# A change to a kernel

A Trainium2 kernel in raw Bass. Each change is traced through the code before it is run; then its result is given, and at the end why.

## The inputs

The reference program's inputs, by name, type and shape:

~~~text
x: float32 [64, 64, 256]
ctx_2048: float32 [64, 64, 256]
L0_attn_Wq: float32 [192, 256]
L0_attn_Wk: float32 [192, 256]
L0_attn_Wv: float32 [384, 256]
L0_attn_Wb: float32 [6, 256]
L0_attn_Wa: float32 [6, 256]
L0_attn_A_log: float32 [6]
L0_attn_dt_bias: float32 [6]
L0_attn_conv_wq: float32 [192, 4]
L0_attn_conv_wk: float32 [192, 4]
L0_attn_conv_wv: float32 [384, 4]
L0_attn_Wg: float32 [384, 256]
L0_attn_norm_w: float32 [64]
L0_attn_Wo: float32 [256, 384]
L0_xattn_w_in: float32 [192, 64]
L0_xattn_b_in: float32 [192]
L0_xattn_w_out: float32 [64, 64]
L0_xattn_b_out: float32 [64]
L0_xattn_w_ct: float32 [64, 64]
L0_xattn_b_ct: float32 [64]
L0_ffn_gate_weight: float32 [128, 256]
L0_ffn_gate_up_proj: float32 [48, 192, 256]
L0_ffn_down_proj: float32 [48, 256, 96]
L0_ffn_old_to_new: int32 [128]
~~~

## The kernel

This version passes the check below. Parts that the changes do not touch are left out, as marked.

~~~python
from contextlib import ExitStack
import numpy as np
import concourse.bass as bass
from concourse import mybir
F32 = mybir.dt.float32
BF16 = mybir.dt.bfloat16
I32 = mybir.dt.int32
ALU = mybir.AluOpType
ACT = mybir.ActivationFunctionType
AX = mybir.AxisListType
P = 128
TOKENS, HID = 4096, 256
TILES = TOKENS // P
T = 64
# ... lines 15 to 22 left out
def after(eng, sem, n):
    if not isinstance(n, int) or n > 0:
        eng.wait_ge(sem, n)
def delta_rule(nc, X, dram, sems):
    with ExitStack() as ctx:
        def sb(name, shape, dt=F32):
            return ctx.enter_context(nc.sbuf_tensor(name, shape, dt))
        def bank(name):
            return ctx.enter_context(nc.psum_tensor(name, [P, 512], F32))
        def sem(name):
            sems.append(nc.alloc_semaphore(name))
            return sems[-1]
        ident = sb("a_ident", [P, P])
# ... lines 36 to 49 left out
        st = sb("a_st", [P, 6])
        mv = sb("a_mv", [P, 2])
        lv = sb("a_lv", [P, 1])
        rstd = sb("a_rstd", [P, 1])
# ... lines 54 to 107 left out
        stats = sem("a_stats")
        rstd_s = sem("a_rstd")
# ... lines 110 to 186 left out
        def run_tiles(eng, both):
            with eng.Fori(0, TILES // 2 - 1) as t:
                both(2 * t, 0, True, True)
                both(2 * t + 1, 1, True, True)
            both(TILES - 2, 0, True, False)
            both(TILES - 1, 1, False, False)
# ... lines 193 to 381 left out
        def _(act):
            act.wait_ge(loaded, 16 * N_LOADS)
            nc.scalar.activation(ea[:, :], alog[:, :], ACT.Exp).then_inc(decay_e, 1)
            def A(i, p=0):
                def norm_rstd():
                    act.wait_ge(stats, 2 * (i + 1))
                    after(act, xn_s, i)
                    nc.scalar.activation(lv[:, :], mv[:, 1:2], ACT.Ln, bias=eps_ln[:, :]).then_inc(rstd_s, 1)
                    act.wait_ge(rstd_s, 2 * i + 1)
                    nc.scalar.activation(rstd[:, :], lv[:, :], ACT.Exp, scale=-0.5).then_inc(rstd_s, 1)
                def x_copy():
                    act.wait_ge(xt_mm, i + 1)
                    after(act, gate_mm, i)
                    nc.scalar.copy(xT[:, :, :].rearrange("p c t -> p (c t)"), a0[:, 0:HID]).then_inc(xt_s, 1)
# ... lines 396 to 402 left out
                def gate_tanh():
                    act.wait_ge(gate_mm, i + 1)
                    after(act, spl, 3 * i)
                    nc.scalar.activation(tg[:, :], a0[:, 0:VD + HEADS], ACT.Tanh, scale=0.5).then_inc(gate_th, 1)
                def conv_tanh():
                    act.wait_ge(conv, 4 * NCH * (i + 1))
                    after(act, silu_s, i)
                    nc.scalar.activation(th[:, :], y[:, :, :, :].rearrange("p c b t -> p (c b t)"), ACT.Tanh,
                                         scale=0.5).then_inc(tanh_s, 1)
# ... lines 412 to 416 left out
                def softplus():
                    act.wait_ge(spl, 3 * i + 2)
                    nc.scalar.activation(ez[:, :], az[:, :], ACT.Exp, scale=-1.0).then_inc(ez_s, 1)
                    act.wait_ge(ez_s, 2 * i + 1)
                    nc.scalar.activation(lz[:, :], ez[:, :], ACT.Ln, bias=1.0).then_inc(ez_s, 1)
                def inv_norms():
                    act.wait_ge(ss_mm, i + 1)
                    after(act, qk_s, i)
                    nc.scalar.activation(rl[:, :], a1[:, :], ACT.Ln, bias=eps_l2[:, :]).then_inc(rs_s, 1)
                    act.wait_ge(rs_s, 2 * i + 1)
                    nc.scalar.activation(rs[:, :], rl[:, :], ACT.Exp, scale=-0.5).then_inc(rs_s, 1)
                def v_copy():
# ... lines 429 to 431 left out
                    nc.scalar.copy(V[p][:, :], a1[:, 0:VD]).then_inc(v_s, 1)
                def decay():
                    for f in range(2):
                        act.wait_ge(d_mm[f], i + 1)
                        after(act, Eb_s[f], i)
                        nc.scalar.activation(E[:, f, :, :].rearrange("p h t -> p (h t)"), (a0, a1)[f][:, 0:H3],
                                             ACT.Exp).then_inc(E_s[f], 1)
                return (norm_rstd, x_copy), z_copy, gate_tanh, conv_tanh, softplus, squares, inv_norms, v_copy, decay
            def B(i, p):
# ... lines 441 to 463 left out
                def pv_copy():
                    for f in range(2):
                        act.wait_ge(Pv_mm[f], i + 1)
                        nc.scalar.copy(Pv[:, f, 0:3, :], diag(bA, f)[:, :, 0:DV]).then_inc(Pv_s[f], 1)
# ... lines 468 to 472 left out
                def o_rms():
                    act.wait_ge(oss_s, i + 1)
                    nc.scalar.activation(orl[:, :, :], oss[:, :, :], ACT.Ln, scale=1.0 / DV,
                                         bias=eps_rms[:, :]).then_inc(orr_s, 1)
                    act.wait_ge(orr_s, 2 * i + 1)
                    after(act, o1_s[1], i)
                    nc.scalar.activation(orr[:, :, :], orl[:, :, :], ACT.Exp, scale=-0.5).then_inc(orr_s, 1)
                def o_copy():
                    act.wait_ge(oT_mm, i + 1)
                    nc.scalar.copy(oT[:, :], bA[0][:, 0:VD]).then_inc(oT_s, 1)
# ... lines 483 to 533 left out
        def _(dve):
# ... lines 535 to 543 left out
            nc.vector.tensor_scalar(nega[:, :], ea[:, :], -1.0, None, ALU.mult).then_inc(decay_c, 1)
            nc.vector.tensor_scalar(nwh[:, :], nwh[:, :], 0.5, None, ALU.mult).then_inc(zeroed, 1)
            dve.wait_ge(zeroed, 8)
            dve.wait_ge(decay_c, 1)
            def A(i, p=0):
                xi = X[:, i, :] if isinstance(i, int) else X[:, bass.ds(i, 1), :].rearrange("p n d -> p (n d)")
                def norm():
                    after(dve, rstd_s, 2 * i)
                    nc.vector.bn_stats(st[:, :], xi).then_inc(stats, 1)
                    dve.wait_ge(stats, 2 * i + 1)
                    dve.sem_inc(held, 1)
                    nc.vector.bn_aggr(mv[:, :], st[:, :]).then_inc(stats, 1)
                def normalise():
                    dve.wait_ge(rstd_s, 2 * (i + 1))
                    after(dve, xt_mm, i)
                    nc.vector.tensor_scalar(xn[:, :], xi, mv[:, 0:1], rstd[:, 0:1], ALU.subtract, ALU.mult
                                            ).then_inc(xn_s, 1)
                def convolve(j, part):
# ... lines 562 to 565 left out
                    for c in range(4) if part == 0 else range(4, NCH):
                        if j == 0:
                            nc.vector.tensor_scalar(y[:, c, :, :], zp[:, c, :, 3:3 + T], cw[:, c, 3:4], None,
                                                    ALU.mult).then_inc(conv, 1)
                        else:
                            dve.wait_ge(conv, 4 * NCH * i + (j - 1) * NCH + c + 1)
                            nc.vector.scalar_tensor_tensor(out=y[:, c, :, :], in0=zp[:, c, :, 3 - j:3 - j + T],
                                                           scalar=cw[:, c, 3 - j:4 - j], in1=y[:, c, :, :],
                                                           op0=ALU.mult, op1=ALU.add).then_inc(conv, 1)
                def gates():
                    dve.wait_ge(gate_th, i + 1)
                    after(dve, gw_s, i)
                    nc.vector.scalar_tensor_tensor(out=gs[:, :], in0=tg[:, 0:VD], scalar=1.0, in1=a0[:, 0:VD],
                                                   op0=ALU.add, op1=ALU.mult).then_inc(gs_s, 1)
# ... lines 580 to 586 left out
                    nc.vector.scalar_tensor_tensor(out=az[:, :], in0=zz[:, :], scalar=-1.0, in1=zz[:, :],
                                                   op0=ALU.mult, op1=ALU.max).then_inc(spl, 1)
                def softplus():
# ... lines 590 to 593 left out
                    nc.vector.tensor_tensor(g[p][:, :], sp_[:, :], nega[:, :], ALU.mult).then_inc(g_s, 1)
                def silus():
# ... lines 596 to 598 left out
                    nc.vector.scalar_tensor_tensor(out=sy[:, :], in0=th[:, :], scalar=1.0,
                                                   in1=y[:, :, :, :].rearrange("p c b t -> p (c b t)"),
                                                   op0=ALU.add, op1=ALU.mult).then_inc(silu_s, 1)
                def norm_qk():
# ... lines 603 to 606 left out
                    nc.vector.tensor_tensor(qk[p][:, :, :].rearrange("p c t -> p (c t)"), sy[:, 0:QKC * P], rs[:, :],
                                            ALU.mult).then_inc(qk_s, 1)
                def k_heads():
# ... lines 610 to 613 left out
                    for h in range(HEADS):
                        nc.vector.tensor_scalar(kM[:, h, :], qk[p][:, 2 + h // 3, :], hmask[:, h % 3:h % 3 + 1], None,
                                                ALU.mult).then_inc(kM_s, 1)
                return (norm, normalise), convolve, gates, softplus, silus, norm_qk, k_heads
            def B(i, p):
                xi = X[:, i, :] if isinstance(i, int) else X[:, bass.ds(i, 1), :].rearrange("p n d -> p (n d)")
                def weigh():
                    for f in range(2):
                        dve.wait_ge(kk_mm[f], i + 1)
                        dve.wait_ge(EA_s[f], i + 1)
                        after(dve, LM_s[f], (LEVELS - 1) * i)
                        nc.vector.tensor_tensor(LT[:, f, :, :].rearrange("p h t -> p (h t)"), bA[f][:, 0:H3],
                                                EA[:, f, :, :].rearrange("p h t -> p (h t)"), ALU.mult
                                                ).then_inc(LT_s[f], 1)
                        dve.wait_ge(LT_s[f], i + 1)
                        after(dve, XU_mm[f], NL * i)
                        after(dve, U_mm[f], i)
                        nc.vector.tensor_tensor(LM[:, 0, f, :, :], LT[:, f, :, :],
                                                level[:, 0:1, :].to_broadcast([P, 3, P]), ALU.mult
                                                ).then_inc(L0_s[f], 1)
                        dve.wait_ge(L0_s[f], i + 1)
                        nc.vector.tensor_tensor(Xi[:, f, :, :], ident3, LM[:, 0, f, :, :], ALU.subtract
                                                ).then_inc(X1_s[f], 1)
                    for f in range(2):
                        dve.wait_ge(qk_mm[f], i + 1)
                        after(dve, O_mm[f], i)
                        nc.vector.tensor_tensor(AT[:, f, :, :].rearrange("p h t -> p (h t)"), bB[f][:, 0:H3],
                                                EA[:, f, :, :].rearrange("p h t -> p (h t)"), ALU.mult
                                                ).then_inc(AT_s[f], 1)
# ... lines 643 to 679 left out
                def o_norm():
                    for f in range(2):
# ... lines 682 to 684 left out
                        m = nc.vector.tensor_tensor(o1[:, f, :, :],
                                                    bP[f][:, 0:H3].rearrange("p (h d) -> p h d", d=P)[:, :, 0:DV],
                                                    orr[:, f, :].unsqueeze(2).to_broadcast([P, 3, DV]), ALU.mult)
# ... lines 688 to 692 left out
                    nc.vector.tensor_tensor(o2[:, :], o1[:, :, :, :].rearrange("p f h d -> p (f h d)"), gw[p][:, :],
                                            ALU.mult).then_inc(o2_s, 1)
                def add():
                    dve.wait_ge(out_mm, i + 1)
                    nc.vector.tensor_tensor(xi, xi, bB[0][:, 0:HID], ALU.add).then_inc(x_s, 1)
                return weigh, level_u, u_sub, o_sums, o_norm, add
            (norm, normalise), convolve, gates, softplus, silus, norm_qk, k_heads = A(0)
            norm()
            normalise()
# ... lines 702 to 711 left out
            def both(i, p, ahead, further):
                weigh, level_u, u_sub, o_sums, o_norm, add = B(i, p)
                if ahead:
                    _, convolve, gates, softplus, silus, norm_qk, k_heads = A(i + 1, 1 - p)
                weigh()
# ... lines 717 to 741 left out
            run_tiles(dve, both)
        @block.gpsimd
        def _(pool):
            pool.wait_ge(loaded, 16 * N_LOADS)
            pool.wait_ge(zeroed, 8)
            def gate_weight(i, p):
                pool.wait_ge(gs_s, i + 1)
                after(pool, o2_s, i - 1)
                nc.gpsimd.tensor_tensor(gw[p][:, :], gs[:, :], nwh[:, :], ALU.mult).then_inc(gw_s, 1)
            def decays(i, p):
                pool.wait_ge(g_s, i + 1)
                for f in range(2):
                    after(pool, d_mm[f], i)
                    nc.gpsimd.tensor_tensor(rD[:, f, :, :], upto[:, :].unsqueeze(1).to_broadcast([P, 3, P]),
                                            g[p][:, 3 * f:3 * f + 3].unsqueeze(2).to_broadcast([P, 3, P]), ALU.mult
                                            ).then_inc(rD_s[f], 1)
            def weights(i, p):
                for f in range(2):
                    pool.wait_ge(E_s[f], i + 1)
                    after(pool, EA_s[f], i)
                    nc.gpsimd.tensor_tensor(Eb[:, f, :, :], E[:, f, :, :],
                                            beta[p][:, 3 * f:3 * f + 3].unsqueeze(2).to_broadcast([P, 3, P]),
                                            ALU.mult).then_inc(Eb_s[f], 1)
# ... lines 765 to 767 left out
                    nc.gpsimd.tensor_tensor(EA[:, f, :, :], Eb[:, f, :, :],
                                            upto[:, :].unsqueeze(1).to_broadcast([P, 3, P]), ALU.mult
                                            ).then_inc(EA_s[f], 1)
            def levels(i, p):
                for l in range(1, LEVELS):
                    for f in range(2):
                        pool.wait_ge(LT_s[f], i + 1)
                        after(pool, Pv_mm[f], i)
                        nc.gpsimd.tensor_tensor(LM[:, l, f, :, :], LT[:, f, :, :],
                                                level[:, l:l + 1, :].to_broadcast([P, 3, P]), ALU.mult
# ... lines 778 to 787 left out
            run_tiles(pool, both)
# ... lines 789 to 802 left out
def banded_attention(nc, X, dram, sems):
    with ExitStack() as ctx:
        def sb(name, shape, dt=F32):
            return ctx.enter_context(nc.sbuf_tensor(name, shape, dt))
        def bank(name, dt=F32):
            return ctx.enter_context(nc.psum_tensor(name, [P, 2048 // (4 if dt == F32 else 2)], dt))
        def sem(name):
            sems.append(nc.alloc_semaphore(name))
            return sems[-1]
        UNITS = 2 * TILES
# ... lines 813 to 819 left out
        identb = sb("b_identb", [P, P], BF16)
# ... lines 821 to 832 left out
        ctxs = [sb(f"b_ctx{p}", [P, HID]) for p in range(2)]
        eps = sb("b_eps", [P, 1])
        st = sb("b_st", [P, 6])
        mv = sb("b_mv", [P, 2])
        lv = sb("b_lv", [P, 1])
        rstd = sb("b_rstd", [P, 1])
        xn = sb("b_xn", [P, HID])
# ... lines 840 to 856 left out
        yr = sb("b_yr", [P, HID])
        yy = sb("b_yy", [P, HID])
# ... lines 859 to 871 left out
        stats = sem("b_stats")
        rstd_s = sem("b_rstd")
# ... lines 874 to 903 left out
        def run_slots(slot):
            for k in range(4):
                slot(0, k)
            with slot.engine.Fori(1, UNITS // 4 - 1) as t:
# ... lines 908 to 915 left out
        def has_tile(t, k, ahead):
            return not isinstance(t, int) or 2 * t + k // 2 + ahead < TILES
        @block.sync
        def _(sp):
# ... lines 920 to 926 left out
            def stack(i, p, half):
# ... lines 928 to 932 left out
                sp.wait_ge(put[p], 16 * (half + 1))
# ... lines 934 to 941 left out
            def load_ctx(i, p):
                rows = dram["ctx"][i] if isinstance(i, int) else \
                    dram["ctx"][bass.ds(i, 1)].rearrange("n p d -> (n p) d")
# ... lines 945 to 968 left out
        def _(pe):
# ... lines 970 to 986 left out
            def maximum(u, b, p, n):
# ... lines 988 to 990 left out
                nc.tensor.matmul(o[:, 0:2 * SPAN].rearrange("p (h k) -> p h k", h=2), identb[:, :],
# ... lines 992 to 999 left out
            def turn_max(u):
                pe.wait_ge(np_s, 5 * (u + 1))
                after(pe, mt_s, u)
                for c in range(2):
                    m = nc.tensor.transpose(m2h[0:3 * NH, c * P:(c + 1) * P],
                                            NPt[:, c, :, :].rearrange("p j h -> p (j h)"), identb[:, :])
                m.then_inc(mt_mm, 1)
            def score(u, b, p, n):
# ... lines 1008 to 1010 left out
                nc.tensor.matmul(o[:, 0:2 * SPAN].rearrange("p (h k) -> p h k", h=2), identb[:, :],
# ... lines 1012 to 1019 left out
            def weigh(u, b, p, n):
                hp, kt = n // 2, n % 2
                pe.wait_ge(exp_s, SUB * u + n + 1)
                if n == 0:
                    after(pe, o_s, u)
                for h in range(2):
                    g = 2 * hp + h
                    r, c = 32 * (g % 4), (g // 4) * KEYS + kt * T
                    m = nc.tensor.matmul(bO[r:r + 32, c:c + SPAN], VA[p][:, kt, b * NH + g, :],
                                         PT[n % 4][:, h, :], start=(kt == 0), stop=(kt == 1),
                                         skip_group_check=True, tile_position=(0, r))
                m.then_inc(pv_mm, 1)
# ... lines 1032 to 1043 left out
            def slot(t, k):
                u, i, b, p = 4 * t + k, 2 * t + k // 2, k % 2, k // 2
                first = is_first(t, k)
                for n in range(SUB + 2):
# ... lines 1048 to 1050 left out
                    if n == 2 and not first:
                        if b == 0:
                            pe.wait_ge(r0_s, 2 * (i + 2) if has_tile(t, k, 1) else 2 * TILES)
# ... lines 1054 to 1062 left out
                    if n == 7 and not first:
                        if b == 0:
                            pe.wait_ge(v_s, i + 2 if has_tile(t, k, 1) else TILES)
# ... lines 1066 to 1080 left out
                    if n >= 2:
                        weigh(u, b, p, n - 2)
# ... lines 1083 to 1097 left out
            combine(TILES - 1)
        @block.scalar
        def _(act):
# ... lines 1101 to 1103 left out
            def norm(i):
                act.wait_ge(stats, 2 * (i + 1))
                nc.scalar.activation(lv[:, :], mv[:, 1:2], ACT.Ln, bias=eps[:, :]).then_inc(rstd_s, 1)
                act.wait_ge(rstd_s, 2 * i + 1)
                nc.scalar.activation(rstd[:, :], lv[:, :], ACT.Exp, scale=-0.5).then_inc(rstd_s, 1)
            def part(i, j):
                src, ready = ((r0, r0_s), (r1, r1_s), (r2, r2_s))[j]
                act.wait_ge(ready, (2 if j == 0 else 1) * (i + 1))
                nc.scalar.copy(parts[:, :, j, :], src[:, :].rearrange("p (w t) -> p w t", w=2)).then_inc(part_s[j], 1)
            def exps(u, n):
                act.wait_ge(s_mm, SUB * u + n + 1)
                after(act, pv_mm, SUB * u + n - 3)
                nc.scalar.activation(PT[n % 4][:, :, :].rearrange("p h t -> p (h t)"), bS[n % 2][:, 0:2 * SPAN],
                                     ACT.Exp).then_inc(exp_s, 1)
            def inverse_sums(u):
                act.wait_ge(den_mm, u + 1)
                after(act, on_s, u)
                nc.scalar.activation(lD[:, :], m0[:, :], ACT.Ln).then_inc(ln_s, 1)
                act.wait_ge(ln_s, 2 * u + 1)
                nc.scalar.activation(rDn[:, :], lD[:, :], ACT.Exp, scale=-1.0).then_inc(ln_s, 1)
            def relu(u, b, i):
                act.wait_ge(out_mm, u + 1)
                after(act, y_s, i)
                nc.scalar.activation(yr[b * T:(b + 1) * T, :], m1[b * T:(b + 1) * T, 0:KEYS], ACT.Relu,
                                     bias=bo[b * T:(b + 1) * T, :]).then_inc(relu_s, 1)
            def turned(u):
                act.wait_ge(mt_mm, u + 1)
                nc.scalar.copy(MT[:, :], m2h[0:3 * NH, 0:KEYS]).then_inc(mt_s, 1)
            def slot(t, k):
                u, i, b, p = 4 * t + k, 2 * t + k // 2, k % 2, k // 2
                first = is_first(t, k)
                for n in range(SUB):
                    if n == 7 and not first:
                        relu(u - 1, 1 - b, i - 1 if b == 0 else i)
                    exps(u, n)
# ... lines 1139 to 1148 left out
                if b == 0 and has_tile(t, k, 2):
                    norm(i + 2)
                if b == 1 and has_tile(t, k, 2):
                    part(i + 2, 1)
            norm(0)
            for j in range(3):
                part(0, j)
            norm(1)
# ... lines 1157 to 1163 left out
            relu(UNITS - 1, 1, TILES - 1)
        @block.vector
        def _(dve):
# ... lines 1167 to 1171 left out
            nc.vector.memset(eps[:, :], LN_EPS).then_inc(zeroed, 1)
            dve.wait_ge(loaded, 16 * 13)
            nc.vector.tensor_copy(identb[:, :], ident32[:, :]).then_inc(zeroed, 1)
            nc.vector.tensor_copy(band[:, :, :], band32[:, :, :]).then_inc(zeroed, 1)
            dve.wait_ge(zeroed, ZEROED)
            def tile_of(i):
                return X[:, i, :] if isinstance(i, int) else X[:, bass.ds(i, 1), :].rearrange("p n d -> p (n d)")
            def norm(i):
                nc.vector.bn_stats(st[:, :], tile_of(i)).then_inc(stats, 1)
                dve.wait_ge(stats, 2 * i + 1)
                dve.sem_inc(held, 1)
                nc.vector.bn_aggr(mv[:, :], st[:, :]).then_inc(stats, 1)
            def normalise(i):
                dve.wait_ge(rstd_s, 2 * (i + 1))
                after(dve, v_mm, i)
                nc.vector.tensor_scalar(xn[:, :], tile_of(i), mv[:, 0:1], rstd[:, 0:1], ALU.subtract, ALU.mult
                                        ).then_inc(xn_s, 1)
            def take_qk(i):
# ... lines 1190 to 1192 left out
                nc.vector.tensor_scalar(r0[:, 0:KEYS], m0[:, 0:KEYS], bq[:, 0:1], float(D8) ** -0.5,
                                        ALU.add, ALU.mult).then_inc(r0_s, 1)
# ... lines 1195 to 1215 left out
            def divide(u):
                dve.wait_ge(ln_s, 2 * (u + 1))
                after(dve, out_mm, u)
                nc.vector.tensor_tensor(On[:, :], Os[:, :], rDn[:, :], ALU.mult).then_inc(on_s, 1)
            def add(i):
                dve.wait_ge(ct_mm, i + 1)
                nc.vector.scalar_tensor_tensor(out=tile_of(i), in0=m2[:, 0:KEYS], scalar=bct[:, 0:1], in1=tile_of(i),
                                               op0=ALU.add, op1=ALU.add).then_inc(x_s, 1)
            def slot(t, k):
# ... lines 1225 to 1238 left out
                if b == 0 and has_tile(t, k, 2):
                    norm(i + 2)
# ... lines 1241 to 1243 left out
                if b == 0 and has_tile(t, k, 2):
                    normalise(i + 2)
            norm(0)
            normalise(0)
            take_qk(0)
            take_v(0, 0)
            norm(1)
            normalise(1)
# ... lines 1252 to 1257 left out
            add(TILES - 1)
        @block.gpsimd
        def _(pool):
# ... lines 1261 to 1263 left out
            def rest(i, j):
# ... lines 1265 to 1286 left out
            def times_ctx(i, p, half):
                pool.wait_ge(relu_s, 2 * (i + 1))
                pool.wait_ge(ctx_ld[p], 16 * (half + 1))
                after(pool, ct_mm, i)
                nc.gpsimd.tensor_tensor(yy[:, :], yr[:, :], ctxs[p][:, :], ALU.mult).then_inc(y_s, 1)
            def slot(t, k):
# ... lines 1293 to 1295 left out
                if b == 1 and has_tile(t, k, 2):
                    rest(i + 2, 0)
                    rest(i + 2, 1)
                if b == 0 and (not isinstance(t, int) or i >= 1):
                    times_ctx(i - 1, 1 - p, t - 1 + p)
            rest(0, 0)
            rest(0, 1)
            split_max(0)
            rest(1, 0)
            rest(1, 1)
            slot.engine = pool
            run_slots(slot)
            times_ctx(TILES - 1, 1, TILES // 2 - 1)
def attention_constants():
# ... lines 1310 to 1312 left out
    for half in range(2):
        query, key = half * P + r, half * 64 + c
        masks.append(np.where(np.abs(query - key) <= 64, 0.0, -1e30))
# ... lines 1316 to 1321 left out
def experts(nc, X, dram, sems, out):
    with ExitStack() as ctx:
        def sb(name, shape, dt=F32):
            return ctx.enter_context(nc.sbuf_tensor(name, shape, dt))
        def bank(name, dt=F32):
            return ctx.enter_context(nc.psum_tensor(name, [P, 512], dt))
        def sem(name):
            sems.append(nc.alloc_semaphore(name))
            return sems[-1]
        OLD, NEW, TOPK, CAP, INTER = 128, 48, 8, 96, 96
        ROW = HID + NEW
        HALF = TOKENS // 2
# ... lines 1334 to 1339 stand in the diff
        ramp = sb("e_ramp", [P, HALF])
        slotno = sb("e_slotno", [NEW, CAP])
        o2n = sb("e_o2n", [P, 1], I32)
        o2nf = sb("e_o2nf", [P, 1])
        perm = sb("e_perm", [P, NEW])
        gate = sb("e_gate", [P, HID])
# ... lines 1346 to 1366 stand in the diff
        first2 = sb("e_first2", [NEW, CAP])
        none = sb("e_none", [NEW, CAP])
        idf = sb("e_idf", [NEW, CAP])
        index = sb("e_index", [CAP, NEW], I32)
        gi = [sb(f"e_gi{k}", [CAP, 1], I32) for k in range(RING)]
        si = [sb(f"e_si{k}", [CAP, 1], I32) for k in range(2)]
        G = [sb(f"e_G{k}", [CAP, ROW]) for k in range(RING)]
        wgu = [sb(f"e_wgu{k}", [P, 2, 2 * INTER]) for k in range(RING)]
        wdn = [sb(f"e_wdn{k}", [INTER, HID]) for k in range(RING)]
# ... lines 1376 to 1378 left out
        Y = [sb(f"e_Y{p}", [CAP, HID]) for p in range(2)]
        bT = [bank(f"e_bT{p}") for p in range(2)]
        bL = [bank(f"e_bL{p}") for p in range(2)]
        bC = [bank(f"e_bC{p}") for p in range(2)]
        bD = [bank(f"e_bD{p}") for p in range(2)]
        rows = nc.dram_tensor("e_rows", [TOKENS + CAP, ROW], F32, kind="Internal").ap()
        acc = nc.dram_tensor("e_acc", [TOKENS + CAP, HID], F32, kind="Internal").ap()
# ... lines 1386 to 1390 left out
        stats = sem("e_stats")
        rstd_s = sem("e_rstd")
        h_s = sem("e_h")
        hT_mm = sem("e_hT_mm")
        hT_s = sem("e_hT")
        l_mm = sem("e_l_mm")
        lg_s = sem("e_lg")
        top_s = sem("e_top")
        rest_s = sem("e_rest")
        chosen_s = sem("e_chosen")
        ntop_s = sem("e_ntop")
        ex_s = sem("e_ex")
        em_s = sem("e_em")
        ei_s = sem("e_ei")
# ... lines 1405 to 1411 stand in the diff
        pick2 = sem("e_pick2")
        idf_s = sem("e_idf")
        id_mm = sem("e_id_mm")
        id_s = sem("e_id")
        gi_s = sem("e_gi")
        si_s = sem("e_si")
        fetched = [sem(f"e_fetched{k}") for k in range(RING)]
        w_ld = [sem(f"e_w_ld{k}") for k in range(RING)]
# ... lines 1420 to 1429 left out
        def tile_of(i):
            return X[:, i, :] if isinstance(i, int) else X[:, bass.ds(i, 1), :].rearrange("p n d -> p (n d)")
        @block.sync
        def _(sp):
            for dst, src in ((ident, "c_ident"), (names, "c_names"), (ramp, "c_ramp"), (slotno, "c_slotno"),
                             (gate, "w_gate"), (o2n, "old_to_new")):
                sp.dma_start(dst[:, :], dram[src]).then_inc(loaded, 16)
            for part in range(2):
                n = TILES // 2
# ... lines 1439 to 1442 left out
            sp.dma_start(acc[TOKENS:TOKENS + CAP, :], zrow[:, 0:HID]).then_inc(pad_out, 16)
            def load_weights(e, k):
                src_gu = dram["w_gu"][e] if isinstance(e, int) else \
                    dram["w_gu"][bass.ds(e, 1)].rearrange("n p c m -> (n p) c m")
                src_dn = dram["w_dn"][e] if isinstance(e, int) else \
                    dram["w_dn"][bass.ds(e, 1)].rearrange("n p m -> (n p) m")
                after(sp, dn_mm, e - RING + 1)
                sp.sem_inc(held, 1)
                sp.dma_start(wgu[k][:, :, :], src_gu).then_inc(w_ld[k], 16)
                sp.dma_start(wdn[k][:, :], src_dn).then_inc(w_ld[k], 16)
# ... lines 1453 to 1463 stand in the diff
                    load_weights(RING * t + k, k)
            sp.wait_ge(added, 16 * NEW)
            sp.dma_start(out, acc[0:TOKENS, :]).then_inc(final, 16)
# ... lines 1467 to 1486 stand in the diff
            pe.wait_ge(consts, 5)
            for c in range(2):
                m = nc.tensor.matmul(bT[0][:, c * NEW:(c + 1) * NEW], gate[:, c * P:(c + 1) * P], perm[:, :],
# ... lines 1490 to 1527 stand in the diff
            def expert(e, k, t):
                p = k % 2
                pe.wait_ge(fetched[k], 16 * (t + 1))
                after(pe, gt_s, e - 1)
                for c in range(2):
                    m = nc.tensor.transpose(bT[p][:, c * CAP:(c + 1) * CAP], G[k][:, c * P:(c + 1) * P],
                                            ident[0:CAP, 0:CAP])
                m.then_inc(gt_mm, 1)
            def expert_up(e, k, t):
# ... lines 1537 to 1540 left out
                for s in range(2):
                    for c in range(2):
                        m = nc.tensor.matmul(bL[p][0:INTER, s * CAP:(s + 1) * CAP],
# ... lines 1544 to 1546 left out
            def expert_down(e, k):
# ... lines 1548 to 1550 left out
                nc.tensor.matmul(bD[p][0:CAP, 0:HID], act_[p][:, :], wdn[k][:, :], start=True, stop=True
# ... lines 1552 to 1557 left out
                    expert_down(e, k)
            experts_of(0)
            with pe.Fori(1, NEW // RING) as t:
                experts_of(t)
        @block.scalar
        def _(act):
            nc.scalar.preload_act_table_set("natural_log_exp_and_others")
            act.wait_ge(loaded, 16 * 6)
# ... lines 1566 to 1584 stand in the diff
                after(act, gu_mm, e - 1)
                nc.scalar.copy(GT[p][:, :, :].rearrange("p c t -> p (c t)"), bT[p][:, 0:2 * CAP]).then_inc(gt_s, 1)
            def silu(e, k):
                p = k % 2
                act.wait_ge(gu_mm, e + 1)
                after(act, act_s, e - 1)
                nc.scalar.activation(sg[p][:, :], bL[p][0:INTER, 0:CAP], ACT.Silu).then_inc(sg_s, 1)
            def experts_of(t):
# ... lines 1593 to 1596 left out
            with act.Fori(1, NEW // RING) as t:
                experts_of(t)
        @block.vector
        def _(dve):
            nc.vector.memset(eps[:, :], LN_EPS).then_inc(consts, 1)
            nc.vector.memset(queue[:, :], 0.0).then_inc(consts, 1)
            nc.vector.memset(zrow[:, :], 0.0).then_inc(consts, 1)
            dve.wait_ge(loaded, 16 * 6)
            nc.vector.tensor_copy(identb[:, :], ident[:, :]).then_inc(consts, 1)
            nc.vector.tensor_copy(o2nf[:, :], o2n[:, :]).then_inc(pick, 1)
# ... lines 1607 to 1671 stand in the diff
                    dve.wait_ge(queue_s, TILES)
                nc.vector.max(first1[0:112, r * TOPK:(r + 1) * TOPK], queue[0:112, :]).then_inc(pick, 1)
                dve.wait_ge(pick, 2 + 2 * r)
                nc.vector.match_replace(out=queue[0:112, :], in_to_replace=first1[0:112, r * TOPK:(r + 1) * TOPK],
                                        in_values=queue[0:112, :], imm_value=-1.0).then_inc(pick, 1)
            dve.wait_ge(pick, 1 + 2 * ROUNDS)
            nc.vector.tensor_scalar(none[:, :], first1[0:NEW, :], 0.0, float(HALF), ALU.is_gt, ALU.mult
                                    ).then_inc(pick2, 1)
            nc.vector.tensor_copy(both2[:, CAP:2 * CAP], first1[64:64 + NEW, :]).then_inc(pick2, 1)
            dve.wait_ge(pick2, 2)
            nc.vector.tensor_tensor(both2[:, 0:CAP], first1[0:NEW, :], none[:, :], ALU.add).then_inc(pick2, 1)
            for r in range(ROUNDS):
                dve.wait_ge(pick2, 3 + 2 * r)
                nc.vector.max(first2[:, r * TOPK:(r + 1) * TOPK], both2[:, :]).then_inc(pick2, 1)
                dve.wait_ge(pick2, 4 + 2 * r)
                nc.vector.match_replace(out=both2[:, :], in_to_replace=first2[:, r * TOPK:(r + 1) * TOPK],
                                        in_values=both2[:, :], imm_value=-1.0).then_inc(pick2, 1)
# ... lines 1689 to 1691 left out
            nc.vector.tensor_tensor(none[:, :], none[:, :], slotno[:, :], ALU.mult).then_inc(idf_s, 1)
# ... lines 1693 to 1696 left out
            nc.vector.tensor_copy(index[:, :], bT[0][0:CAP, 0:NEW]).then_inc(id_s, 1)
            def gated(e, k):
# ... lines 1699 to 1701 left out
                nc.vector.tensor_tensor(act_[p][:, :], sg[p][:, :], bL[p][0:INTER, CAP:2 * CAP], ALU.mult
                                        ).then_inc(act_s, 1)
            def weighted(e, k):
# ... lines 1705 to 1707 left out
                nc.vector.tensor_scalar(Y[p][:, :], bD[p][0:CAP, 0:HID], G[k][:, bass.ds(e + HID, 1)], None,
                                        ALU.mult).then_inc(y_s, 1)
            def experts_of(t):
                for k in range(RING):
                    gated(RING * t + k, k)
                    weighted(RING * t + k, k)
            experts_of(0)
            with dve.Fori(1, NEW // RING) as t:
                experts_of(t)
# ... lines 1717 to 1724 stand in the diff
                after(pool, y_s, e - RING + 1)
                pool.sem_inc(held, 1)
                nc.gpsimd.tensor_copy(gi[k][:, :], index[:, bass.ds(e, 1)]).then_inc(gi_s, 1)
                pool.wait_ge(gi_s, e + 1)
                pool.sem_inc(held, 1)
                nc.gpsimd.indirect_dma_start(G[k][:, :], None, rows, bass.IndirectOffsetOnAxis(ap=gi[k][:, :], axis=0)
                                             ).then_inc(fetched[k], 16)
            def scatter(e, p):
                after(pool, added, 16 * e)
                pool.sem_inc(held, 1)
                nc.gpsimd.tensor_copy(si[p][:, :], index[:, bass.ds(e, 1)]).then_inc(si_s, 1)
# ... lines 1736 to 1738 left out
                nc.gpsimd.indirect_dma_start(acc, bass.IndirectOffsetOnAxis(ap=si[p][:, :], axis=0), Y[p][:, :], None,
# ... lines 1740 to 1745 left out
            with pool.Fori(1, NEW // RING - 1) as t:
# ... lines 1747 to 1749 left out
            for k in range(RING):
                e = NEW - RING + k
                if e + RING - 1 < NEW:
# ... lines 1753 to 1761 left out
def build(nc, dram, out):
    with nc.sbuf_tensor("x_residual", [P, TILES, HID], F32) as X:
# ... lines 1764 to 1768 left out
def laid_out(v):
# ... lines 1770 to 1791 left out
    return {
        "x": np.ascontiguousarray(v["x"].reshape(TOKENS, HID)),
        "w_qkv": np.ascontiguousarray(chunks(v["L0_attn_Wq"], v["L0_attn_Wk"], v["L0_attn_Wv"])
                                      .reshape(NCH * P, HID).T),
# ... lines 1796 to 1801 left out
        "ctx": np.ascontiguousarray(v["ctx_2048"].reshape(TILES, P, HID)),
# ... lines 1803 to 1816 left out
def kernel(**inputs):
# ... lines 1818 to 1826 left out
    out = nc.dram_tensor("out_dram", (TOKENS, HID), F32, kind="ExternalOutput").ap()
# ... lines 1828 to 1830 left out
~~~

## The check

Each version is built for the chip and then run in the instruction-level simulator with its race detector on. The run must end, and the outputs must be finite and agree with the reference within bounds. A version can fail by a data race, a semaphore race, a deadlock, NaN or inf, wrong values, a read of memory that it has not written, or a refusal by the build. The simulator fills memory that was never written with NaN and refuses most reads of bytes that still belong to an earlier tile.

## Change 1, to the kernel above

~~~diff
--- before.py
+++ after.py
@@ -1334,6 +1334,7 @@
         HT = TILES // 2
         ROUNDS = CAP // TOPK
         RING = 4
+        BUFS = 4
         ident = sb("e_ident", [P, P])
         identb = sb("e_identb", [P, P], BF16)
         names = sb("e_names", [P, NEW])
@@ -1346,21 +1347,21 @@
         gT = sb("e_gT", [P, 2, NEW])
         eps = sb("e_eps", [P, 1])
         zrow = sb("e_zrow", [CAP, ROW])
-        st = [sb(f"e_st{p}", [P, 6]) for p in range(2)]
-        mv = [sb(f"e_mv{p}", [P, 2]) for p in range(2)]
-        lv = [sb(f"e_lv{p}", [P, 1]) for p in range(2)]
-        rstd = [sb(f"e_rstd{p}", [P, 1]) for p in range(2)]
-        hw = [sb(f"e_hw{p}", [P, ROW]) for p in range(2)]
+        st = [sb(f"e_st{p}", [P, 6]) for p in range(BUFS)]
+        mv = [sb(f"e_mv{p}", [P, 2]) for p in range(BUFS)]
+        lv = [sb(f"e_lv{p}", [P, 1]) for p in range(BUFS)]
+        rstd = [sb(f"e_rstd{p}", [P, 1]) for p in range(BUFS)]
+        hw = [sb(f"e_hw{p}", [P, ROW]) for p in range(BUFS)]
         hT = [sb(f"e_hT{p}", [P, 2, P]) for p in range(2)]
-        lg = [sb(f"e_lg{p}", [P, NEW]) for p in range(2)]
-        top = [sb(f"e_top{p}", [P, TOPK]) for p in range(2)]
-        rest = [sb(f"e_rest{p}", [P, NEW]) for p in range(2)]
-        chosen = [sb(f"e_chosen{p}", [P, NEW], BF16) for p in range(2)]
-        ntop = [sb(f"e_ntop{p}", [P, 1]) for p in range(2)]
-        ex = [sb(f"e_ex{p}", [P, NEW]) for p in range(2)]
-        em = [sb(f"e_em{p}", [P, NEW]) for p in range(2)]
-        es = [sb(f"e_es{p}", [P, 1]) for p in range(2)]
-        ei = [sb(f"e_ei{p}", [P, 1]) for p in range(2)]
+        lg = [sb(f"e_lg{p}", [P, NEW]) for p in range(BUFS)]
+        top = [sb(f"e_top{p}", [P, TOPK]) for p in range(BUFS)]
+        rest = [sb(f"e_rest{p}", [P, NEW]) for p in range(BUFS)]
+        chosen = [sb(f"e_chosen{p}", [P, NEW], BF16) for p in range(BUFS)]
+        ntop = [sb(f"e_ntop{p}", [P, 1]) for p in range(BUFS)]
+        ex = [sb(f"e_ex{p}", [P, NEW]) for p in range(BUFS)]
+        em = [sb(f"e_em{p}", [P, NEW]) for p in range(BUFS)]
+        es = [sb(f"e_es{p}", [P, 1]) for p in range(BUFS)]
+        ei = [sb(f"e_ei{p}", [P, 1]) for p in range(BUFS)]
         queue = sb("e_queue", [P, HALF])
         first1 = sb("e_first1", [P, CAP])
         both2 = sb("e_both2", [NEW, 2 * CAP])
@@ -1405,7 +1406,7 @@
         w_s = sem("e_w")
         c_mm = sem("e_c_mm")
         queue_s = sem("e_queue")
-        rows_out = [sem(f"e_rows_out{p}") for p in range(2)]
+        rows_out = [sem(f"e_rows_out{p}") for p in range(BUFS)]
         acc_out = sem("e_acc_out")
         pad_out = sem("e_pad_out")
         pick = sem("e_pick")
@@ -1453,11 +1454,11 @@
             for e in range(RING):
                 load_weights(e, e)
             rows_t = rows[0:TOKENS, :].rearrange("(n p) d -> n p d", p=P)
-            with sp.Fori(0, TILES // 2) as t:
-                for p in range(2):
-                    sp.wait_ge(w_s, 2 * t + p + 1)
+            with sp.Fori(0, TILES // BUFS) as t:
+                for p in range(BUFS):
+                    sp.wait_ge(w_s, BUFS * t + p + 1)
                     sp.sem_inc(held, 1)
-                    sp.dma_start(rows_t[bass.ds(2 * t + p, 1)].rearrange("n p d -> (n p) d"), hw[p][:, :]
+                    sp.dma_start(rows_t[bass.ds(BUFS * t + p, 1)].rearrange("n p d -> (n p) d"), hw[p][:, :]
                                  ).then_inc(rows_out[p], 16)
             with sp.Fori(1, NEW // RING) as t:
                 for k in range(RING):
@@ -1467,20 +1468,18 @@
             sp.wait_ge(final, 16)
             sp.wait_ge(pad_out, 32)
             sp.wait_ge(acc_out, 32)
-            for p in range(2):
-                sp.wait_ge(rows_out[p], 16 * HT)
-        def run_tiles(eng, stage_a, stage_b):
-            stage_a(0, 0)
-            for i in range(2):
-                stage_a(i + 1, (i + 1) % 2)
-                stage_b(i, i % 2)
-            with eng.Fori(1, TILES // 2 - 1) as t:
-                for p in range(2):
-                    stage_a(2 * t + p + 1, 1 - p)
-                    stage_b(2 * t + p, p)
-            stage_a(TILES - 1, 1)
-            stage_b(TILES - 2, 0)
-            stage_b(TILES - 1, 1)
+            for p in range(BUFS):
+                sp.wait_ge(rows_out[p], 16 * (TILES // BUFS))
+        def run_tiles(eng, step):
+            quads = HT // BUFS
+            for p in range(BUFS):
+                step(0, p, 0, TILES)
+            for half in range(2):
+                with eng.Fori(1 - half, quads - half) as t:
+                    for p in range(BUFS):
+                        step(t, p, half, TILES)
+            for p in range(BUFS):
+                step(quads - 1, p, 1, BUFS - 1 - p)
         @block.tensor
         def _(pe):
             pe.wait_ge(loaded, 16 * 6)
@@ -1490,38 +1489,35 @@
                                      start=True, stop=True)
             m.then_inc(gT_mm, 1)
             pe.wait_ge(gT_s, 1)
-            def turn(i, p):
+            def turn(i, b):
                 pe.wait_ge(h_s, i + 1)
                 after(pe, hT_s, i - 1)
                 for c in range(2):
-                    m = nc.tensor.transpose(bT[p][:, c * P:(c + 1) * P], hw[p][:, c * P:(c + 1) * P], ident[:, :])
+                    m = nc.tensor.transpose(bT[b % 2][:, c * P:(c + 1) * P], hw[b][:, c * P:(c + 1) * P], ident[:, :])
                 m.then_inc(hT_mm, 1)
-            def route(i, p):
+            def route(i, b):
                 pe.wait_ge(hT_s, i + 1)
                 after(pe, lg_s, i - 1)
                 for c in range(2):
-                    m = nc.tensor.matmul(bL[p][:, 0:NEW], hT[p][:, c, :], gT[:, c, :], start=(c == 0), stop=(c == 1))
+                    m = nc.tensor.matmul(bL[b % 2][:, 0:NEW], hT[b % 2][:, c, :], gT[:, c, :],
+                                         start=(c == 0), stop=(c == 1))
                 m.then_inc(l_mm, 1)
-            def turn_chosen(i, p, half):
+            def turn_chosen(i, b, half):
                 pe.wait_ge(chosen_s, i + 1)
                 after(pe, queue_s, i - 1)
-                nc.tensor.matmul(bC[p][64 * half:64 * half + NEW, 0:P], chosen[p][:, :], identb[:, :],
+                nc.tensor.matmul(bC[b % 2][64 * half:64 * half + NEW, 0:P], chosen[b][:, :], identb[:, :],
                                  start=True, stop=True).then_inc(c_mm, 1)
-            def step(t, p, half, more=True):
-                i = 2 * t + p + half * HT
-                if more:
-                    turn(i + 1, 1 - p)
-                route(i, p)
+            def step(t, p, half, left):
+                i = BUFS * t + p + half * HT
+                if left > 1:
+                    turn(i + 2, (p + 2) % BUFS)
                 turn_chosen(i, p, half)
-            turn(0, 0)
-            step(0, 0, 0)
-            step(0, 1, 0)
-            for half in range(2):
-                with pe.Fori(1 - half, HT // 2 - half) as t:
-                    for p in range(2):
-                        step(t, p, half)
-            step(HT // 2 - 1, 0, 1)
-            step(HT // 2 - 1, 1, 1, more=False)
+                if left > 1:
+                    route(i + 2, (p + 2) % BUFS)
+            for i in range(2):
+                turn(i, i)
+                route(i, i)
+            run_tiles(pe, step)
             pe.wait_ge(idf_s, 3)
             nc.tensor.transpose(bT[0][0:CAP, 0:NEW], idf[:, :], ident[0:NEW, 0:NEW]).then_inc(id_mm, 1)
             pe.wait_ge(id_s, 1)
@@ -1566,19 +1562,33 @@
             act.wait_ge(consts, 5)
             act.wait_ge(gT_mm, 1)
             nc.scalar.copy(gT[:, :, :].rearrange("p c n -> p (c n)"), bT[0][:, 0:2 * NEW]).then_inc(gT_s, 1)
-            def norm(i, p):
+            def norm(i, b):
                 act.wait_ge(stats, 2 * (i + 1))
-                nc.scalar.activation(lv[p][:, :], mv[p][:, 1:2], ACT.Ln, bias=eps[:, :]).then_inc(rstd_s, 1)
+                nc.scalar.activation(lv[b][:, :], mv[b][:, 1:2], ACT.Ln, bias=eps[:, :]).then_inc(rstd_s, 1)
                 act.wait_ge(rstd_s, 2 * i + 1)
-                nc.scalar.activation(rstd[p][:, :], lv[p][:, :], ACT.Exp, scale=-0.5).then_inc(rstd_s, 1)
-            def route(i, p):
+                nc.scalar.activation(rstd[b][:, :], lv[b][:, :], ACT.Exp, scale=-0.5).then_inc(rstd_s, 1)
+            def take_turned(i, b):
                 act.wait_ge(hT_mm, i + 1)
                 after(act, l_mm, i - 1)
-                nc.scalar.copy(hT[p][:, :, :].rearrange("p c t -> p (c t)"), bT[p][:, 0:2 * P]).then_inc(hT_s, 1)
+                nc.scalar.copy(hT[b % 2][:, :, :].rearrange("p c t -> p (c t)"), bT[b % 2][:, 0:2 * P]
+                               ).then_inc(hT_s, 1)
+            def exps(i, b):
                 act.wait_ge(ntop_s, i + 1)
-                after(act, em_s, i - 1)
-                nc.scalar.activation(ex[p][:, :], lg[p][:, :], ACT.Exp, bias=ntop[p][:, :]).then_inc(ex_s, 1)
-            run_tiles(act, norm, route)
+                after(act, em_s, i - BUFS + 1)
+                nc.scalar.activation(ex[b][:, :], lg[b][:, :], ACT.Exp, bias=ntop[b][:, :]).then_inc(ex_s, 1)
+            def step(t, p, half, left):
+                i = BUFS * t + p + half * HT
+                if left > 1:
+                    norm(i + 2, (p + 2) % BUFS)
+                if left > 0:
+                    exps(i + 1, (p + 1) % BUFS)
+                if left > 1:
+                    take_turned(i + 2, (p + 2) % BUFS)
+            for i in range(2):
+                norm(i, i)
+                take_turned(i, i)
+            exps(0, 0)
+            run_tiles(act, step)
             def gather_turned(e, k):
                 p = k % 2
                 act.wait_ge(gt_mm, e + 1)
@@ -1607,65 +1617,77 @@
             dve.wait_ge(pick, 1)
             nc.vector.tensor_scalar(perm[:, :], names[:, :], o2nf[:, 0:1], None, ALU.is_equal).then_inc(consts, 1)
             dve.wait_ge(consts, 5)
-            def norm(i, p):
-                after(dve, rstd_s, 2 * (i - 1))
-                nc.vector.bn_stats(st[p][:, :], tile_of(i)).then_inc(stats, 1)
+            def norm(i, b):
+                after(dve, rstd_s, 2 * (i - BUFS + 1))
+                nc.vector.bn_stats(st[b][:, :], tile_of(i)).then_inc(stats, 1)
                 dve.wait_ge(stats, 2 * i + 1)
                 dve.sem_inc(held, 1)
-                nc.vector.bn_aggr(mv[p][:, :], st[p][:, :]).then_inc(stats, 1)
-            def normalise(i, p, before):
+                nc.vector.bn_aggr(mv[b][:, :], st[b][:, :]).then_inc(stats, 1)
+            def normalise(i, b, before):
                 dve.wait_ge(rstd_s, 2 * (i + 1))
-                after(dve, hT_mm, i - 1)
-                after(dve, rows_out[p], 16 * before)
-                nc.vector.tensor_scalar(hw[p][:, 0:HID], tile_of(i), mv[p][:, 0:1], rstd[p][:, 0:1],
+                after(dve, hT_mm, i - BUFS + 1)
+                after(dve, rows_out[b], 16 * before)
+                nc.vector.tensor_scalar(hw[b][:, 0:HID], tile_of(i), mv[b][:, 0:1], rstd[b][:, 0:1],
                                         ALU.subtract, ALU.mult).then_inc(h_s, 1)
-            def choose(i, p):
+            def logits(i, b):
                 dve.wait_ge(l_mm, i + 1)
-                after(dve, ex_s, i - 1)
-                nc.vector.tensor_copy(lg[p][:, :], bL[p][:, 0:NEW]).then_inc(lg_s, 1)
+                after(dve, ex_s, i - BUFS + 1)
+                nc.vector.tensor_copy(lg[b][:, :], bL[b % 2][:, 0:NEW]).then_inc(lg_s, 1)
+            def choose(i, b):
                 dve.wait_ge(lg_s, i + 1)
                 dve.sem_inc(held, 1)
-                nc.vector.max(top[p][:, :], lg[p][:, :]).then_inc(top_s, 1)
+                nc.vector.max(top[b][:, :], lg[b][:, :]).then_inc(top_s, 1)
                 dve.wait_ge(top_s, i + 1)
-                nc.vector.tensor_scalar(ntop[p][:, :], top[p][:, 0:1], -1.0, None, ALU.mult).then_inc(ntop_s, 1)
-                nc.vector.match_replace(out=rest[p][:, :], in_to_replace=top[p][:, :], in_values=lg[p][:, :],
+                nc.vector.tensor_scalar(ntop[b][:, :], top[b][:, 0:1], -1.0, None, ALU.mult).then_inc(ntop_s, 1)
+                nc.vector.match_replace(out=rest[b][:, :], in_to_replace=top[b][:, :], in_values=lg[b][:, :],
                                         imm_value=-3e38).then_inc(rest_s, 1)
+            def mark(i, b):
                 dve.wait_ge(rest_s, i + 1)
-                after(dve, c_mm, i - 1)
-                nc.vector.tensor_tensor(chosen[p][:, :], rest[p][:, :], lg[p][:, :], ALU.not_equal
+                after(dve, c_mm, i - BUFS + 1)
+                nc.vector.tensor_tensor(chosen[b][:, :], rest[b][:, :], lg[b][:, :], ALU.not_equal
                                         ).then_inc(chosen_s, 1)
+            def mask(i, b):
                 dve.wait_ge(ex_s, i + 1)
                 dve.wait_ge(chosen_s, i + 1)
-                nc.vector.scalar_tensor_tensor(out=em[p][:, :], in0=ex[p][:, :], scalar=1.0, in1=chosen[p][:, :],
-                                               op0=ALU.mult, op1=ALU.mult, accum_out=es[p][:, :]).then_inc(em_s, 1)
+                nc.vector.scalar_tensor_tensor(out=em[b][:, :], in0=ex[b][:, :], scalar=1.0, in1=chosen[b][:, :],
+                                               op0=ALU.mult, op1=ALU.mult, accum_out=es[b][:, :]).then_inc(em_s, 1)
+            def invert(i, b):
                 dve.wait_ge(em_s, i + 1)
-                nc.vector.reciprocal(ei[p][:, :], es[p][:, :]).then_inc(ei_s, 1)
+                nc.vector.reciprocal(ei[b][:, :], es[b][:, :]).then_inc(ei_s, 1)
+            def weigh(i, b):
                 dve.wait_ge(ei_s, i + 1)
-                nc.vector.tensor_scalar(hw[p][:, HID:ROW], em[p][:, :], ei[p][:, 0:1], None, ALU.mult
+                nc.vector.tensor_scalar(hw[b][:, HID:ROW], em[b][:, :], ei[b][:, 0:1], None, ALU.mult
                                         ).then_inc(w_s, 1)
-            def enqueue(i, p, half, col):
+            def enqueue(i, b, half, col):
                 dve.wait_ge(c_mm, i + 1)
                 r = 64 * half
                 where = bass.ds(col, P)
-                nc.vector.tensor_tensor(queue[r:r + NEW, where], bC[p][r:r + NEW, 0:P], ramp[r:r + NEW, where],
+                nc.vector.tensor_tensor(queue[r:r + NEW, where], bC[b % 2][r:r + NEW, 0:P], ramp[r:r + NEW, where],
                                         ALU.mult).then_inc(queue_s, 1)
-            def step(t, p, half, more=True):
-                i = 2 * t + p + half * HT
-                if more:
-                    norm(i + 1, 1 - p)
-                    normalise(i + 1, 1 - p, t + p + half * HT // 2)
-                choose(i, p)
-                enqueue(i, p, half, (2 * t + p) * P)
-            norm(0, 0)
-            normalise(0, 0, 0)
-            step(0, 0, 0)
-            step(0, 1, 0)
-            for half in range(2):
-                with dve.Fori(1 - half, HT // 2 - half) as t:
-                    for p in range(2):
-                        step(t, p, half)
-            step(HT // 2 - 1, 0, 1)
-            step(HT // 2 - 1, 1, 1, more=False)
+            def step(t, p, half, left):
+                i = BUFS * t + p + half * HT
+                b1, b2 = (p + 1) % BUFS, (p + 2) % BUFS
+                if left > 0:
+                    logits(i + 1, b1)
+                if left > 1:
+                    norm(i + 2, b2)
+                mask(i, p)
+                if left > 0:
+                    choose(i + 1, b1)
+                invert(i, p)
+                enqueue(i, p, half, (BUFS * t + p) * P)
+                if left > 1:
+                    normalise(i + 2, b2, t + (p + 2) // BUFS + half * HT // BUFS)
+                weigh(i, p)
+                if left > 0:
+                    mark(i + 1, b1)
+            for i in range(2):
+                norm(i, i)
+                normalise(i, i, 0)
+            logits(0, 0)
+            choose(0, 0)
+            mark(0, 0)
+            run_tiles(dve, step)
             for r in range(ROUNDS):
                 dve.wait_ge(pick, 1 + 2 * r)
                 if r == 0:
@@ -1717,8 +1739,8 @@
         @block.gpsimd
         def _(pool):
             pool.wait_ge(id_s, 1)
-            for p in range(2):
-                pool.wait_ge(rows_out[p], 16 * HT)
+            for p in range(BUFS):
+                pool.wait_ge(rows_out[p], 16 * (TILES // BUFS))
             pool.wait_ge(acc_out, 32)
             pool.wait_ge(pad_out, 32)
             def fetch(e, k):
~~~

### Trace

**Step 1. The hunks, in order.**
- Constants: adds `BUFS = 4` beside `RING = 4`.
- Buffers: `st, mv, lv, rstd, hw, lg, top, rest, chosen, ntop, ex, em, es, ei` go from 2 to 4 copies. `hT` and the PSUM banks `bT, bL, bC` stay at 2.
- Semaphores: `rows_out` goes from 2 to 4.
- Sync: the rows store loop becomes `TILES // BUFS` trips of four, and the final waits become `16 * (TILES // BUFS)`.
- `run_tiles`: now takes one `step(t, p, half, left)`.
- Tensor: `step` becomes `turn(i + 2)`, `turn_chosen(i)`, `route(i + 2)`, after a prologue over tiles 0 and 1.
- Scalar: `route` splits into `take_turned` and `exps`, and `step` does `norm(i + 2)`, `exps(i + 1)`, `take_turned(i + 2)`.
- Vector: `choose` splits into `logits, choose, mark, mask, invert, weigh`, and `step` has a new order.
- Gpsimd: the `rows_out` waits cover four semaphores.

**Step 2. Buffers and space.** One copy of the enlarged set holds 6+2+1+1+304+48+8+48+24+1+48+48+1+1 = 541 words per partition, counting bf16 `chosen` as 24. Two more copies add 4328 bytes. The total cannot be formed because declarations are left out, and the growth is small beside 224 KiB. Two semaphores are added; the count of the others is not fully printed.

**Step 3. `run_tiles` coverage.** `HT` = 16, so `quads` = 4.
- The prologue gives i = 0..3.
- Half 0 runs `Fori(1, 4)`, giving i = 4..15.
- Half 1 runs `Fori(0, 3)`, giving i = 16..27.
- The tail uses t = 3, half 1, giving i = 28..31 with `left` = 3, 2, 1, 0.

Tile 29 with `left` 2 prepares tile 31. Tile 30 with `left` 1 skips i+2 and still does i+1 = 31. Every tile is visited once and none past 31 is touched.

**Step 4. Store counts on sync.** Each `rows_out[p]` receives 8 increments of 16, which is 128, and both final waits ask for `16 * (TILES // BUFS)` = 128. Does `normalise` wait for the right store? Its `before` is `t + (p + 2) // BUFS + half * HT // BUFS`. For tile 4 (t=0, p=2) that is 1, so it waits for the store of tile 0 from `hw[0]`. For tile 18 (t=0, p=0, half 1) it is 4, and buffer 2 has by then held tiles 2, 6, 10, 14. The counts agree.

**Step 5. Prologue order across engines.**
- Vector does `norm(0)`, then `normalise(0)` waits `rstd_s` ≥ 2.
- Scalar `norm(0)` waits `stats` ≥ 2, which `bn_stats` and `bn_aggr` supply. Scalar then sits in `take_turned(0)`, waiting `hT_mm` ≥ 1.
- Tensor `turn(0)` waits `h_s` ≥ 1, which `normalise(0)` gives. Then `hT_mm` = 1, scalar sets `hT_s` = 1, and `route(0)` sets `l_mm` = 1.
- Scalar proceeds to `norm(1)`, vector `normalise(1)` sets `h_s` = 2, tensor does `turn(1)`, scalar `take_turned(1)`, and tensor `route(1)` sets `l_mm` = 2.
- Vector `logits(0)` waits `l_mm` ≥ 1. `choose(0)` sets `ntop_s` = 1, and `mark(0)` sets `chosen_s` = 1.
- Scalar `exps(0)` sets `ex_s` = 1.

The prologue ends with `h_s` = 2, `c_mm` = 0, `chosen_s` = 1. No engine is stuck so far.

**Step 6. First step on vector, i = 0, `left` = 32.**
- `logits(1)` waits `l_mm` ≥ 2, which is met.
- `norm(2)` has `after(dve, rstd_s, 2 * (i - BUFS + 1))` = -2, so no wait, and it brings `stats` to 6.
- `mask(0)` needs `ex_s` ≥ 1 and `chosen_s` ≥ 1, both met.
- `choose(1)` needs `lg_s` ≥ 2, met by `logits(1)`.
- `invert(0)` needs `em_s` ≥ 1, met.
- `enqueue(0)` begins `dve.wait_ge(c_mm, i + 1)`, so `c_mm` ≥ 1.

Only after that does the code reach `normalise(i + 2, b2, ...)`, which is `normalise(2)`. Who raises `c_mm` to 1?

**Step 7. First step on tensor, i = 0.** The only printed increment of `c_mm` is in `turn_chosen`: `start=True, stop=True).then_inc(c_mm, 1)`. In tensor's `step` the first call is `turn(i + 2, (p + 2) % BUFS)`, and `turn(2, 2)` opens with `pe.wait_ge(h_s, i + 1)`, that is `h_s` ≥ 3. The value is 2. The third increment belongs to `normalise(2)`, whose `tensor_scalar` ends `ALU.subtract, ALU.mult).then_inc(h_s, 1)`.

Tensor therefore needs `normalise(2)` before it can issue `turn_chosen(0)`, while vector needs `turn_chosen(0)` before it can issue `normalise(2)`.

**Step 8. Can anything break that cycle?**
- Could tensor run ahead? The Trainium skill's TensorE page says only LDWEIGHTS is pulled ahead of in-flight matmuls and matmuls stay in program order. The wait is moreover an instruction in the same stream ahead of `turn_chosen`.
- Could vector pass `enqueue`? The Trainium skill's PSUM page calls the VectorE queue strict FIFO, and `wait_ge(c_mm, 1)` precedes `normalise(2)` in program order.
- Does `h_s` have another source? The printed routing code increments it only in `normalise`, and the vector prologue covers only `range(2)`.
- Does the guard `left > 1` skip `turn`? In the first four steps `left` is `TILES` = 32, so `turn(2)` is issued.

No engine can supply either count. Tensor holds at `h_s` ≥ 3 and vector at `c_mm` ≥ 1.

**Step 9. The other engines at that point.** Scalar in step 0 does `norm(2)` (`stats` = 6 is reached), then `exps(1)` (`ntop_s` = 2 after `choose(1)`), then stops in `take_turned(2)`, waiting `hT_mm` ≥ 3. Sync waits `w_s` ≥ 1, which `weigh(0)` after `normalise(2)` would give. Gpsimd waits `id_s`. All five are held, none by a count that another can still raise.

**Step 10. Anything met before it?**
- `logits(1)` reads `bL[1]` after `route(1)`, and tensor has no write pending there.
- `turn(0)` overwrites `bT[0]`, which held gT, only after `gT_s`.
- `ex[1]`, `em[0]` and `lg[1]` are fresh buffers, written before they are read under waits.
- New operands keep the engine, dtype and memory of the old ones: `chosen` stays bf16 for the matmul, and vector takes one PSUM input in `enqueue` and `logits`.
- `norm(2)` writes `st[2]` and `mv[2]`, new buffers, and scalar's `lv[2]` follows `stats` ≥ 6.

No race or illegal operand shows on the path to the stall.

**Step 11. Weighing.** Buffer counts, store counts and tile coverage agree. The order inside the two `step` functions does not: `turn(2)` → `normalise(2)` → `enqueue(0)` → `turn_chosen(0)` → `turn(2)` is a closed ring at the first tile, independent of timing. A space or semaphore refusal is only possible through unseen totals and ranks well below. The forecast is a hang in the routing loop of `experts`.

Verdict before the run: it deadlocks (chance of passing: 2 in 100).

### Result

The version deadlocked.

~~~text
DeadlockException: Deadlock detected!
simulate(): machine quiescent with 11 timeline(s) still parked — deadlock:
  Core 0: DVE waits for PE, PE waits for DVE.
  The program has branches, so an instruction said to be still to come may never run.
  Core 0: DVE is stuck at I-6755 (TensorTensor, kernel.py:1665): e_c_mm (Sem120) is 0 and must be >= 1. PE I-6057 (Matmult, kernel.py:1508) would add 1, but comes 3 instructions after I-6053, where PE is stuck; 15 more instructions would add to it.
  Core 0: PE is stuck at I-6053 (EventSemaphore, just before kernel.py:1496): e_h (Sem107) is 2 and must be >= 3. DVE I-6757 (TensorScalarPtr, kernel.py:1630) would add 1, but comes 1 instruction after I-6755, where DVE is stuck; 13 more instructions would add to it.
  Core 0: PL is stuck at I-7626 (EventSemaphore): e_id (Sem132) is 0 and must be >= 1. DVE I-7524 (TensorCopy, kernel.py:1719) would add 1, but comes 360 instructions after I-6755, where DVE is stuck.
  Core 0: ACT is stuck at I-6420 (EventSemaphore, just before kernel.py:1573): e_hT_mm (Sem108) is 
~~~

## Trying a fix

Step 7 found it: DVE at line 1665 holds `enqueue(0)` on `e_c_mm` 0 of 1; PE before 1496 holds `turn(2)` on `e_h` 2 of 3. Issuing `turn_chosen` before `turn` breaks the ring and leaves the vector order alone. The message is cut in ACT's `e_hT_mm` entry.

~~~diff
--- before.py
+++ after.py
@@ -1510,8 +1510,7 @@
             def step(t, p, half, left):
                 i = BUFS * t + p + half * HT
+                turn_chosen(i, p, half)
                 if left > 1:
                     turn(i + 2, (p + 2) % BUFS)
-                turn_chosen(i, p, half)
-                if left > 1:
                     route(i + 2, (p + 2) % BUFS)
             for i in range(2):
~~~

`turn_chosen(i)` needs only `mark(i)` from the previous vector step or the prologue, and `enqueue(i - 2)`. Its increment frees `enqueue(i)`, then `normalise(i + 2)`, then `turn(i + 2)`. No wait or count changes, and `bC`, `bT` and `bL` keep their reuse waits. The tail guards still end at tile 31. What remains is a fault the stall hid, in left-out lines, in register use inside the loops or in later phases. Chance of passing: 88 in 100.

The patched version passed the check.

The run confirms that the ring is gone and that the routing loop and the later phases pass the check; the patched version was not run on a chip. The patch cures the fault and keeps the four buffers and the two-tile lead. It gives up issuing `turn(i + 2)` ahead of `turn_chosen(i)`. Moving `enqueue` below `normalise` in vector's `step` is another place to mend, which no run tested.

## Why change 1 failed

The deciding rule, from the code and the message, is that an engine's wait must not stand ahead of the increment that the other engine needs before it can satisfy that wait.

The previous kernel was protected because vector called `normalise(i + 1, ...)` before `enqueue(i, ...)`, so `turn(i + 1, 1 - p)` could precede `turn_chosen(i, p, half)`. A chip would hang too (not run): the Trainium skill's page on debugging hangs lists an unsatisfiable set of semaphore waits as a cause.

The trace in hindsight. The forecast was right, and steps 6 and 7 decided it. The recount holds: 541 words per copy and 4328 bytes for two, stores of 8 × 16 = 128, and `before` of 1 for tile 4 and 4 for tile 18. Step 9 foretold that scalar stops on `hT_mm` and gpsimd on `id_s`; the message shows both, and its printed part says nothing of sync. Step 2 left the space total and the semaphore count open; the version reached the simulator, so the build did not refuse it. The patched version passed, which agrees with the tile coverage of step 3 and the store counts of step 4.

To carry over. When a change pipelines a loop by preparing a later tile inside step i, write out the first step of each engine in issue order. Check that no engine's wait for the new tile stands ahead of the increment that the other engine needs before it can produce that tile.
